# A change to a kernel

A Trainium2 kernel in raw Bass. Each change is traced through the code before it is run; then its result is given, and at the end why.

## The inputs

From the reference program:

~~~python
kernel_name = 'mk_macaron_d2_jaxref_r8_0cad33'
~~~

The reference program's inputs, by name, type and shape:

~~~text
L0_attn_x: float32 [4, 256, 512]
L0_attn_wq: float32 [512, 512]
L0_attn_wk: float32 [512, 128]
L0_attn_wv: float32 [512, 128]
L0_attn_wo: float32 [512, 512]
L0_ffn_gate_w: float32 [8, 512]
L0_ffn_base_w: float32 [512, 512]
L0_ffn_base_b: float32 [512]
L0_ffn_lora_A: float32 [8, 16, 512]
L0_ffn_lora_B: float32 [8, 512, 16]
L1_attn_in_proj_w: float32 [18560, 512]
L1_attn_conv_w: float32 [10240, 1, 4]
L1_attn_conv_b: float32 [10240]
L1_attn_dt_bias: float32 [128]
L1_attn_D: float32 [128]
L1_attn_norm_w: float32 [8192]
L1_attn_out_proj_w: float32 [512, 8192]
L1_ffn_W_gate: float32 [1376, 512]
L1_ffn_W_up: float32 [1376, 512]
L1_ffn_W_down: float32 [512, 1376]
~~~

## The kernel

This version passes the check below. Parts that the changes do not touch are left out, as marked.

~~~python
from contextlib import ExitStack
import numpy as np
import concourse.bass as bass
from concourse import mybir
ALU = mybir.AluOpType
ACT = mybir.ActivationFunctionType
F32 = mybir.dt.float32
F32R = mybir.dt.float32r
BF16 = mybir.dt.bfloat16
AX = mybir.AxisListType
P = 128
B, S, D = 4, 256, 512
# ... lines 13 to 21 left out
NF = -(-F // P)
MH, MP, NG, NST = 128, 64, 8, 128
INTER = MH * MP
TPG = INTER // NG // P
# ... lines 26 to 35 left out
def build(nc, x_in, w0_in, b0_in, lb_in, wqkv_in, wo_in, fa_in, fb_in, ma_in, mb_in, dtw_in, chp_in, cst_in, out):
# ... lines 37 to 128 left out
    gt = place("gt", [P, 2, NT * P], F32)
# ... lines 130 to 143 left out
    sq = place("sq", [P, NT * P], F32)
    sqt = place("sqt", [P, 512], F32)
# ... lines 146 to 196 left out
    m_y, m_yx, m_yg, m_yhi, m_ylo, m_sq, m_ss, m_out, m_osum = (
        sem(n) for n in ("m_y", "m_y_skip", "m_y_gated", "m_y_hi", "m_y_lo", "m_sq", "m_sumsq", "m_out_product",
                         "m_out_summed"))
    m_sqt = sem("m_square")
# ... lines 201 to 212 left out
    B0G = 2 * NF
    B0F = B0G + NG * TPG
# ... lines 215 to 218 left out
    FREE = 2
# ... lines 220 to 246 left out
    def conv_acc(g, c):
        n = conv_index(g, c)
        if n == 0 or n == 1:
            return sq[:, 512 * n:512 * n + 512]
        if n == 2:
            return sqt[:, :]
        if n == 3 or n == 4:
            return gt[:, 1, 512 * (n - 3):512 * (n - 3) + 512]
# ... lines 255 to 270 left out
    def _(sp):
# ... lines 272 to 294 left out
        def load_B(n, src, g=0, per=0):
# ... lines 296 to 298 left out
            elif m >= B0G or per:
                sp.wait_ge(m_out, g * (NT * per // 2) + OB + NT * ((m - B0G) // 2 + 1))
# ... lines 301 to 314 left out
        def mamba_B(i, g):
            src = mb_in[g * TPG + i] if isinstance(g, int) else mb_in[bass.ds(g * TPG + i, 1)].squeeze(0)
            load_B(B0G + i, src, g, TPG)
# ... lines 318 to 369 left out
    def _(pool):
# ... lines 371 to 385 left out
        nc.gpsimd.tensor_scalar(bh[:, :], bh[:, :], 0.5, None, ALU.mult).then_inc(const_b, 1)
        pool.wait_ge(const_b, 1)
        def bias(i, k):
            for t in range(NT + AHEAD - 3):
# ... lines 390 to 398 left out
                if i == 1 and 1 <= t <= 4:
                    lo_A(t - 1)
                if i == 1 and t == 5:
                    lo_B(0)
        bias(0, 0)
        nc.gpsimd.memset(kBD[0][:, :, :, :, :].bitcast(F32), 0.0).then_inc(pads, 1)
        def key_lo(b, j):
            rows = slice(32 * j, 32 * j + 32)
            kk = kBD[b % 2]
            pool.wait_ge(a_kh, 4 * b + j + 1)
            if b or j:
                pool.wait_ge(a_kl, 4 * b + j)
            if b:
                pool.wait_ge(a_p, 16 * (b - 1) + j + 4)
            else:
                pool.wait_ge(pads, 2)
            nc.gpsimd.tensor_tensor(kk[rows, 1, :, j, :], kT[rows, :, b * S:(b + 1) * S],
                                    kk[rows, 0, :, j, :].bitcast(F32), ALU.subtract).then_inc(a_kl, 1)
        layer_rstd(1, 4)
        layer_rstd(1, 5)
        for t in range(NT):
            pool.wait_ge(a_qh, t + 1)
            nc.gpsimd.tensor_tensor(qk[:, t % 2, 0:NH, HD:2 * HD].bitcast(F32R), qs[:, t % 2, :, :],
                                    qk[:, t % 2, 0:NH, 0:HD], ALU.subtract).then_inc(a_ql, 1)
            if AHEAD + 2 <= t + 3 < NT:
                layer_rstd(1, t + 3)
            if t >= 4:
                pool.wait_ge(a_ql, t + 1)
                key_lo(0, t - 4)
                pool.wait_ge(a_kl, t - 3)
        pool.wait_ge(a_proj, NT)
        nc.gpsimd.memset(kBD[1][:, :, :, :, :].bitcast(F32), 0.0).then_inc(pads, 1)
        for n in range(16 * B):
            b, s = n // 16, n % 16
            nk = 1 + s // 8
            pool.wait_ge(a_rc, n + 1)
            if s == 0:
                pool.wait_ge(a_kl, 4)
            elif b + 1 < B and 4 <= s < 8:
                pool.wait_ge(a_kl, 4 * (b + 1) + s - 3)
            sl = probs(n)[:, 0:nk, :, :].rearrange("p c j k -> p j c k")
            r = rc[:, n % RS, :].unsqueeze(2).unsqueeze(3).to_broadcast([P, 4, nk, P])
            nc.gpsimd.tensor_tensor(sl, sl, r, ALU.mult).then_inc(a_p, 1)
            if b + 1 < B and 3 <= s < 7:
                key_lo(b + 1, s - 3)
        def lo_A(n, g=0, per=0):
            pool.wait_ge(A_hi, g * per + n + 1)
            slot = n % SLOTA
            nc.gpsimd.tensor_tensor(wAl[:, slot, :], rawA[:, slot, :], wAh[:, slot, :].bitcast(F32),
                                    ALU.subtract).then_inc(A_lo, 1)
        def lo_B(n, g=0, per=0):
            pool.wait_ge(B_hi, g * per + n + 1)
            slot = n % SLOTB
            nc.gpsimd.tensor_tensor(wBl[:, slot, :], rawB[:, slot, :], wBh[:, slot, :].bitcast(F32),
                                    ALU.subtract).then_inc(B_lo, 1)
        for t in range(3):
            layer_rstd(2, t)
        bias(1, 2)
        def swiglu(i, k, a0, b0):
            steps = ln_steps(i, k)
            layer_rstd(k, AHEAD)
            layer_rstd(k, AHEAD + 1)
            for s in range(2 * NF):
                if s + 2 < 2 * NF or i == 0:
                    lo_A(a0 + 2 * (s + 2))
                    lo_A(a0 + 2 * (s + 2) + 1)
                if s + 1 < 2 * NF:
                    lo_B(b0 + s + 1)
                if s == NF and i == 0:
                    layer_rstd(k + 1, 0)
                    layer_rstd(k + 1, 1)
                if s in steps:
                    kn, t = steps[s]
                    if t % 4 < 2:
                        layer_rstd(kn, t + 2)
        swiglu(0, 3, 0, 0)
        lo_A(A0M + 4)
        lo_A(A0M + 5)
        for t in range(AHEAD, NT):
            layer_rstd(4, t)
# ... lines 479 to 495 stand in the diff
            nc.gpsimd.tensor_tensor(rstd[:, :], ss[:, :], cst[:, C_POW:C_POW + NT],
                                    ALU.pow).then_inc(m_rstd, 1)
# ... lines 498 to 522 stand in the diff
        lo_A(A0G + 5)
        pool.sem_inc(m_sq, FREE)
        pool.sem_inc(m_var, FREE)
        pool.sem_inc(m_rstd, FREE)
        step(0, 0, first=True)
        step(1, 0)
        for g in range(NG - 1):
            for v in range(2, TPG):
                step(v, g)
            step(0, g + 1)
            step(1, g + 1)
        for v in range(2, TPG - 1):
            step(v, NG - 1, last=True)
        finish()
        swiglu(1, 5, A0F, B0F)
    @block.scalar
    def _(act):
        def layer_hi(k, t, bank):
            act.wait_ge(ln_tp, 8 * k + t + 1)
            nc.scalar.activation(xTh[:, :, t * P:(t + 1) * P], ps[:, bank, :].rearrange("p (k t) -> p k t", k=KC),
                                 ACT.Copy).then_inc(ln_hi, 1)
        def normalise(k, t):
            a, n = t % 2, 8 * k + t
            act.wait_ge(ln_shift, SHIFTS[k] + t + 1)
            if n >= 2:
                act.wait_ge(ln_tp, n - 1)
            nc.scalar.activation(work[:, a, :], x[:, t, :], ACT.Identity, bias=bsh[:, a:a + 1],
                                 scale=brs[:, a:a + 1]).then_inc(ln_norm, 1)
        def w0_split(kc):
            act.wait_ge(w0_s[kc], 16)
            nc.scalar.activation(w0h[:, kc, :], w0raw[:, kc, :], ACT.Copy).then_inc(w0_hi, 1)
        def attention_constants():
            nc.scalar.activation(identb[:, :], ident, ACT.Copy).then_inc(act_step, 1)
            for j in range(4):
                nc.scalar.activation(negb[:, j, :], cst[:, C_NEG:C_NEG + P], ACT.Copy).then_inc(act_step, 1)
        w0_split(0)
        normalise(0, 0)
        w0_split(1)
        layer_hi(0, 0, 1)
        w0_split(2)
        w0_split(3)
        normalise(0, 1)
        act.wait_ge(lb_s, 16)
        nc.scalar.activation(lbh[:, :], lb_raw[:, :], ACT.Copy).then_inc(wres_hi, 1)
        def hi_A(n, g=0, per=0):
            act.wait_ge(rawA_s[n % SLOTA], g * (16 * per // SLOTA) + after_slot_fill(n, SLOTA))
            nc.scalar.activation(wAh[:, n % SLOTA, :], rawA[:, n % SLOTA, :], ACT.Copy).then_inc(A_hi, 1)
        def hi_B(n, g=0, per=0):
            act.wait_ge(rawB_s[n % SLOTB], g * (16 * per // SLOTB) + after_slot_fill(n, SLOTB))
            nc.scalar.activation(wBh[:, n % SLOTB, :], rawB[:, n % SLOTB, :], ACT.Copy).then_inc(B_hi, 1)
        def experts(i, k):
            if i == 1:
                normalise(k, 0)
                normalise(k, 1)
                layer_hi(k, 0, 1)
            for t in range(NT + AHEAD - 1):
                layer_hi(*ln_tile(k, t + 1), 1)
                if t + 2 < NT + AHEAD:
                    normalise(*ln_tile(k, t + 2))
                if 0 <= t - 1 < NT:
                    n = 8 * i + t - 1
                    act.wait_ge(l0_lwt, n + 1)
                    if n >= 2:
                        act.wait_ge(l0_lora, n - 1)
                    nc.scalar.activation(lwTh[:, n % 2, :], ps[:, 0, 0:P], ACT.Copy).then_inc(l0_lwhi, 1)
                if 0 <= t < NT:
                    act.wait_ge(l0_max, 8 * i + t + 1)
                    nc.scalar.activation(e2[:, t % 2, :], v8[:, t % 2, 0:1], ACT.Exp, bias=v8[:, t % 2, 1:2],
                                         scale=-1.0).then_inc(l0_exp, 1)
                if i == 0 and t == 1:
                    attention_constants()
                if i == 0 and t == 2:
                    act.wait_ge(wq_s, 16)
                    nc.scalar.activation(wqh[:, :, :], wqraw[:, :, :], ACT.Copy).then_inc(wres_hi, 1)
                if i == 0 and t == 4:
                    act.wait_ge(wo_s, 16)
                    nc.scalar.activation(woh[:, :, :], worh[:, :, :], ACT.Copy).then_inc(wres_hi, 1)
                if i == 1 and 1 <= t <= 4:
                    hi_A(t - 1)
                if i == 1 and t == 5:
# ... lines 603 to 676 left out
                if s + 1 < 2 * NF:
                    hi_B(b0 + s + 1)
                act.wait_ge(f_gu, 2 * n + 1)
                if n >= 2:
                    act.wait_ge(f_h, n - 1)
                nc.scalar.activation(gs[:, n % 2, :], ps[:, 2 * (n % 2), :], ACT.Silu).then_inc(f_g, 1)
                if s in steps:
                    layer_hi(*steps[s], 2 - 2 * (n % 2))
                act.wait_ge(f_h, n + 1)
                if s >= 2:
                    act.wait_ge(m_out, DN[i] + s - 1)
                nc.scalar.activation(hh[:, n % 2, :], hs[:, n % 2, :], ACT.Copy).then_inc(f_hh, 1)
        act.wait_ge(l0_lora, 2 * NT)
        act.wait_ge(chp_s, 16)
        swiglu(0, 3, 0, 0)
        def fetch_params(slot, g):
            if isinstance(g, int):
                px, pbc = chp[:, g * TPG * PX:(g + 1) * TPG * PX], chp[:, CP_BC + g * 2 * PBC:CP_BC + (g + 1) * 2 * PBC]
            else:
                px = chp[:, bass.ds(g * (TPG * PX), TPG * PX)]
                pbc = chp[:, bass.ds(g * (2 * PBC) + CP_BC, 2 * PBC)]
            nc.scalar.activation(gpar[:, slot, 0:TPG * PX], px, ACT.Copy).then_inc(m_par, 1)
            nc.scalar.activation(gpar[:, slot, TPG * PX:], pbc, ACT.Copy).then_inc(m_par, 1)
        def fetch_starts(to, g, n):
            heads = slice(2 * TPG * g, 2 * TPG * g + n) if isinstance(g, int) else bass.ds(g * (2 * TPG), n)
            nc.scalar.activation(to[:, :, :], ctok[:, :, heads], ACT.Copy).then_inc(m_par, 1)
        def param(slot, tile, which):
            at = TPG * PX + tile * PBC + which if tile < 2 else (tile - 2) // 2 * PX + which
            return gpar[:, slot, at:at + 1]
        def conv_start(g, c, slot):
            n = conv_index(g, c)
            act.wait_ge(m_in, chunk_count(g, c))
            if n >= 6:
                act.wait_ge(m_conv, n - 1)
            elif n == 5:
                act.wait_ge(ln_tp, 40)
            nc.scalar.activation(conv_acc(g, c), ps[:, chunk_bank(g, c), :], ACT.Identity,
                                 bias=param(slot, c // 2, 4),
                                 scale=param(slot, c // 2, 3)).then_inc(m_acc, 1)
        def conv_silu(g, c):
            tile, half = c // 2, slice(512 * (c % 2), 512 * (c % 2) + 512)
            act.wait_ge(m_tap, 3 * conv_index(g, c) + 3)
            if tile < 2:
                dst = (bT, cT)[tile][:, half]
                if not (isinstance(g, int) and g == 0):
                    act.wait_ge(m_cb, g * B)
            else:
                v = (tile - 2) // 2
                dst = xc[:, v % 2, half]
                if not (isinstance(g, int) and g * TPG + v < 2):
                    act.wait_ge(m_yg, 2 * (g * TPG + v - 1) + FREE)
            nc.scalar.activation(dst, conv_acc(g, c), ACT.Silu).then_inc(m_conv, 1)
        def gate_silu(g, c):
            v = (c // 2 - 2) // 2
            act.wait_ge(m_in, chunk_count(g, c))
            if not (isinstance(g, int) and g * TPG + v < 2):
                act.wait_ge(m_ylo, 2 * (g * TPG + v - 1) + FREE)
                act.wait_ge(m_sq, 2 * (g * TPG + v - 1) + FREE)
            nc.scalar.activation(gt[:, v % 2, 512 * (c % 2):512 * (c % 2) + 512], ps[:, chunk_bank(g, c), :],
                                 ACT.Silu).then_inc(m_gate, 1)
        def spans(v, g, p):
            k = g * TPG + v
            if k == 0:
                act.wait_ge(m_first[p], 48)
            else:
                act.wait_ge(m_rows[v % 2], 16 * (k // 2 + v % 2))
            for h in range(2):
                for t in range(4 * p, 4 * p + 4):
                    start = ctok[:, t, h:h + 1] if k == 0 else gc1[:, t, h:h + 1] if v == 0 else gc0[:, t, 2 * v + h:2 * v + h + 1]
                    last = nc.scalar.activation(eb[:, v % 2, h, t, :], eb[:, v % 2, h, t, :], ACT.Relu, bias=start,
                                                scale=-1.0)
            last.then_inc(m_neg, 1)
        def decay_exp(v, g, p):
            act.wait_ge(m_neg, 2 * (g * TPG + v) + p + 1)
            e = eb[:, v % 2, :, 4 * p:4 * p + 4, :].rearrange("p h t q -> p h (t q)")
            nc.scalar.activation(e, e, ACT.Exp, scale=-1.0).then_inc(m_exp, 1)
        def y_hi(g, v, p):
            k = g * TPG + v
            act.wait_ge(m_yg, 2 * k + p + 1 + FREE)
            act.wait_ge(m_out, g * (NT * TPG // 2) + OB + NT * (v // 2) - 4 + 4 * p)
# ... lines 757 to 762 stand in the diff
            gate = [c for c in todo if c not in conv]
            slot = 0
            tiles = step_tiles(v, last)
            if v == 0:
                act.wait_ge(m_yhi, 2 * g * TPG + FREE)
            for i in tiles[:len(tiles) // 2]:
                hi_A(A0G + i, g, NA_G)
            if v == 0:
                fetch_params(0, g)
                fetch_starts(gc0, g, 2 * TPG)
                act.wait_ge(m_par, 6 * (g + 1) + 3)
            elif v == TPG - 1:
                slot = 1
                fetch_params(1, g + 1)
                fetch_starts(gc1, g + 1, 2)
                act.wait_ge(m_par, 6 * (g + 1) + 6)
            vn = next_step(v, g)
            conv_start(gn, conv[0], slot)
            spans(*vn, 0)
            conv_start(gn, conv[1], slot)
            for i in tiles[len(tiles) // 2:]:
                hi_A(A0G + i, g, NA_G)
            if len(conv) > 2:
                conv_silu(gn, conv[0])
                conv_start(gn, conv[2], slot)
# ... lines 788 to 794 stand in the diff
                conv_start(gn, conv[5], slot)
                spans(*vn, 1)
                conv_silu(gn, conv[4])
                conv_silu(gn, conv[5])
            else:
                spans(*vn, 1)
# ... lines 801 to 809 stand in the diff
            if v % 2 == 1:
                hi_B(B0G + v + 1, g, TPG)
                hi_B(B0G + v + 2, g, TPG)
        def finish():
            for u in range(4):
# ... lines 815 to 821 stand in the diff
                layer_hi(5, t - 1, YBANK[(t - 1) % 2])
            layer_hi(5, AHEAD - 1, YBANK[(AHEAD - 1) % 2])
        def dt_act(p, i):
            cols = slice(512 * p, 512 * p + 512)
            if i == 0:
                act.wait_ge(m_dtp, p + 1)
                nc.scalar.activation(dts[:, 0, cols], ps[:, (3, 6)[p], :], ACT.Identity,
                                     bias=chp[:, CP_DT:CP_DT + 1]).then_inc(m_dts, 1)
                return
            act.wait_ge(m_dts, 4 * p + i)
            if i == 1:
                nc.scalar.activation(dts[:, 1, cols], dts[:, 0, cols], ACT.Abs).then_inc(m_dts, 1)
            elif i == 2:
                nc.scalar.activation(dts[:, 2, cols], dts[:, 1, cols], ACT.Exp, scale=-1.0).then_inc(m_dts, 1)
            else:
                nc.scalar.activation(dts[:, 1, cols], dts[:, 2, cols], ACT.Ln, bias=1.0).then_inc(m_dts, 1)
        def dt_tokens(p):
            act.wait_ge(m_dtt, p + 1)
            nc.scalar.activation(dtt[:, 4 * p:4 * p + 4, :], ps[:, (7, 6)[p], :].rearrange("p (t h) -> p t h", t=4),
                                 ACT.Copy).then_inc(m_dttok, 1)
        def running_sums(p):
            act.wait_ge(m_cst, p + 1)
            nc.scalar.activation(csf[:, 4 * p:4 * p + 4, :], ps[:, 4, :].rearrange("p (t l) -> p t l", t=4),
                                 ACT.Copy).then_inc(m_csf, 1)
        def token_sums(p):
            act.wait_ge(m_ctt, p + 1)
            nc.scalar.activation(ctok[:, 4 * p:4 * p + 4, :], ps[:, 7, :].rearrange("p (t h) -> p t h", t=4),
                                 ACT.Copy).then_inc(m_ctok, 1)
        def end_decay(p):
            act.wait_ge(m_end, p + 1)
            nc.scalar.activation(wdt[:, 2 * p:2 * p + 2, :],
                                 ps[:, YBANK[p], 0:2 * P].rearrange("p (b h) -> p b h", b=2), ACT.Exp).then_inc(m_u, 1)
        def first_exp(p):
            e = eb[:, 0, :, NT + 2 * p:NT + 2 * p + 2, :].rearrange("p h t q -> p h (t q)")
            nc.scalar.activation(e, e, ACT.Exp)
            decay_exp(0, 0, p)
        fetch_params(1, 0)
        act.wait_ge(m_par, 2)
        conv_start(0, 0, 1)
        hi_A(A0M + 4)
        hi_A(A0M + 5)
        layer_hi(4, 4, 4)
        dt_act(0, 0)
        dt_act(0, 1)
        layer_hi(4, 5, 5)
        dt_act(0, 2)
        conv_start(0, 2, 1)
        layer_hi(4, 6, 4)
        layer_hi(4, 7, 5)
        dt_act(0, 3)
        conv_start(0, 4, 1)
        hi_B(B0G)
        hi_B(B0G + 1)
        dt_tokens(0)
        dt_act(1, 0)
        dt_act(1, 1)
        dt_act(1, 2)
        running_sums(0)
        dt_act(1, 3)
        conv_start(0, 1, 1)
        conv_start(0, 3, 1)
        dt_tokens(1)
        token_sums(0)
        conv_silu(0, 0)
        conv_silu(0, 2)
        conv_start(0, 5, 1)
        running_sums(1)
        conv_silu(0, 4)
        conv_silu(0, 1)
        conv_silu(0, 3)
        gate_silu(0, 6)
        token_sums(1)
        spans(0, 0, 0)
        conv_silu(0, 5)
        gate_silu(0, 7)
        hi_A(A0G + 5)
        end_decay(0)
        end_decay(1)
        first_exp(0)
        spans(0, 0, 1)
# ... lines 902 to 918 left out
    def _(dve):
# ... lines 920 to 933 left out
        def layer_norm(k, t):
# ... lines 935 to 938 left out
            nc.vector.tensor_scalar(work[:, s, :], x[:, t, :], bmv[:, s, 0:1], brs[:, s:s + 1],
                                    ALU.subtract, ALU.mult).then_inc(ln_norm, 1)
        def shift(k, t):
# ... lines 942 to 945 left out
            nc.vector.tensor_scalar(bsh[:, a:a + 1], bmv[:, a, 0:1], brs[:, a:a + 1], -1.0, ALU.mult,
                                    ALU.mult).then_inc(ln_shift, 1)
# ... lines 948 to 962 left out
        def experts(i, k):
# ... lines 964 to 988 left out
            for t in range(NT + AHEAD - 1):
# ... lines 990 to 994 left out
                if 0 <= t - 2 < NT:
# ... lines 996 to 998 left out
                    nc.vector.scalar_tensor_tensor(out=x[:, m, 0:HALF0], in0=ps[:, 2 + m % 3, 0:HALF0], scalar=0.5,
                                                   in1=x[:, m, 0:HALF0], op0=ALU.mult, op1=ALU.add)
                    nc.vector.scalar_tensor_tensor(out=x[:, m, HALF0:D], in0=ps[:, 5 + m % 3, 0:D - HALF0], scalar=0.5,
                                                   in1=x[:, m, HALF0:D], op0=ALU.mult,
# ... lines 1003 to 1008 left out
                if 0 <= t < NT:
# ... lines 1010 to 1019 left out
                    nc.vector.tensor_scalar(dn[:, s, 0:1], e2[:, s, :], 1.0, 0.5, ALU.add, ALU.mult)
                    link(nc.vector.tensor_scalar(oh[:, s, 1, :], iota, i8f[:, s, 1:2], e2[:, s, :],
                                                 ALU.is_equal, ALU.mult))
# ... lines 1023 to 1026 left out
                    nc.vector.scalar_tensor_tensor(
# ... lines 1028 to 1030 left out
                        op0=ALU.mult, op1=ALU.mult).then_inc(l0_lw, 1)
        dve.wait_ge(cst_in_s, 16)
        experts(0, 0)
        def rope(t):
# ... lines 1035 to 1042 left out
            for m, (h0, nh) in enumerate(((0, 24), (24, 16))):
# ... lines 1044 to 1047 left out
                nc.vector.tensor_tensor(t1, src, cos.unsqueeze(1).to_broadcast([P, nh, HD]), ALU.mult)
                for o in range(2):
                    last = nc.vector.tensor_tensor(
                        rs[:, h0:h0 + nh, 8 * o:8 * o + 8], src[:, :, 8 - 8 * o:16 - 8 * o],
                        sin[:, 8 * o:8 * o + 8].unsqueeze(1).to_broadcast([P, nh, 8]), ALU.mult)
# ... lines 1053 to 1059 left out
        def attention():
# ... lines 1061 to 1079 left out
            for n in range(N + LAG + 4):
                if n < N:
# ... lines 1082 to 1089 left out
                    nc.vector.tensor_scalar(nm[:, n % 2, :], mx[:, n % 2, :], -HD ** -0.5, None,
                                            ALU.mult).then_inc(a_nm, 1)
# ... lines 1092 to 1116 left out
        def swiglu(i, k):
# ... lines 1118 to 1123 left out
            for s in range(2 * NF):
# ... lines 1125 to 1132 left out
                nc.vector.tensor_tensor(hs[:, n % 2, :], ps[:, 2 * (n % 2) + 1, :], gs[:, n % 2, :],
                                        ALU.mult).then_inc(f_h, 1)
# ... lines 1135 to 1149 left out
                if s % NF == NF - 1 and (i, s) != (0, 2 * NF - 1):
                    dve.wait_ge(m_out, DN[i] + s + 1)
                    for q in range(4):
                        t = 4 * (s // NF) + q
                        nc.vector.scalar_tensor_tensor(out=x[:, t, :], in0=ps[:, 4 + q, :], scalar=0.5, in1=x[:, t, :],
                                                       op0=ALU.mult, op1=ALU.add).then_inc(x_new, 1)
# ... lines 1156 to 1166 left out
        def taps(g, c, which=(1, 2, 3)):
# ... lines 1168 to 1170 left out
            for j in which:
# ... lines 1172 to 1175 left out
                nc.vector.scalar_tensor_tensor(out=acc[:, :, j:S], in0=src[:, :, 0:S - j],
                                               scalar=param(g, c // 2, 3 - j), in1=acc[:, :, j:S],
                                               op0=ALU.mult, op1=ALU.add).then_inc(m_tap, 1)
        def mask_cb(g, b):
# ... lines 1180 to 1182 left out
            nc.vector.tensor_tensor(cbD[:, 2 * b:2 * b + 2, :], same, tri.unsqueeze(1).to_broadcast([P, 2, P]), ALU.mult)
            nc.vector.tensor_copy(cbO[:, b, :], ps[:, bank, P:2 * P]).then_inc(m_cbm, 1)
        def scale_x(v, g, p):
# ... lines 1186 to 1189 left out
            nc.vector.tensor_tensor(xdt[:, 4 * p:4 * p + 4, :].rearrange("p t (h d) -> p t h d", h=2), src,
                                    dtt[:, 4 * p:4 * p + 4, h].unsqueeze(3).to_broadcast([P, 4, 2, MP]), ALU.mult)
            nc.vector.tensor_tensor(xo[:, 2 * p:2 * p + 2, :].rearrange("p t (h d) -> p t h d", h=2), src[:, 0:4:2],
                                    wdt[:, 2 * p:2 * p + 2, h].unsqueeze(3).to_broadcast([P, 2, 2, MP]),
                                    ALU.mult).then_inc(m_xdt, 1)
        def decay_off(v, g, p):
# ... lines 1196 to 1205 left out
            nc.vector.tensor_tensor(e, e, w.unsqueeze(1).to_broadcast([P, 2, 2 * P]), ALU.mult)
        def decay(v, g, p):
# ... lines 1208 to 1210 left out
            nc.vector.tensor_tensor(e, e, w.unsqueeze(1).to_broadcast([P, 2, 4 * P]), ALU.mult).then_inc(m_s, 1)
        def skip(g, v, p):
            k = 2 * (g * TPG + v) + p
            half = slice(512 * p, 512 * p + 512)
            dve.wait_ge(m_y, k + 1 + FREE)
            nc.vector.scalar_tensor_tensor(out=xc[:, v % 2, half], in0=xc[:, v % 2, half],
                                           scalar=param(g, 2 + 2 * v, 5), in1=ps[:, YBANK[p], :], op0=ALU.mult,
                                           op1=ALU.add).then_inc(m_yx, 1)
        def gate(g, v, p):
            k = 2 * (g * TPG + v) + p
            half = slice(512 * p, 512 * p + 512)
            dve.wait_ge(m_yx, k + 1 + FREE)
            dve.wait_ge(m_gate, k + 1)
            nc.vector.tensor_tensor(gt[:, v % 2, half], xc[:, v % 2, half], gt[:, v % 2, half],
                                    ALU.mult).then_inc(m_yg, 1)
        def y_lo(g, v, p):
            half = slice(512 * p, 512 * p + 512)
            dve.wait_ge(m_yhi, 2 * (g * TPG + v) + p + 1 + FREE)
            nc.vector.scalar_tensor_tensor(out=yTl[:, v % 2, half], in0=gt[:, v % 2, half],
                                           scalar=param(g, 2 + 2 * v, 6), in1=yTh[:, v % 2, half].bitcast(F32),
                                           op0=ALU.mult, op1=ALU.subtract).then_inc(m_ylo, 1)
        def update(g, t):
# ... lines 1233 to 1235 left out
            nc.vector.scalar_tensor_tensor(out=x[:, t, :], in0=oacc[:, t, :], scalar=rstd[:, t:t + 1],
                                           in1=x[:, t, :], op0=ALU.mult, op1=ALU.add).then_inc(x_new, 1)
# ... lines 1238 to 1250 left out
        def mean_square(g, bank):
            dve.wait_ge(m_ss, g + 1 + FREE)
            nc.vector.tensor_scalar(ss[:, :], ps[:, bank, 0:NT], 1.0 / GROUP, EPS, ALU.mult,
                                    ALU.add).then_inc(m_var, 1)
        def last_mean_square(p):
            dve.wait_ge(m_ss, NG + p + FREE)
            nc.vector.tensor_scalar(ss[:, 4 * p:4 * p + 4], ps[:, SBANK[p], 0:4], 1.0 / GROUP, EPS, ALU.mult,
# ... lines 1258 to 1337 left out
        def add_down(t):
            nc.vector.scalar_tensor_tensor(out=x[:, t, :], in0=ps[:, t, :], scalar=0.5, in1=x[:, t, :],
                                           op0=ALU.mult, op1=ALU.add).then_inc(x_new, 1)
# ... lines 1341 to 1347 left out
        def decay_rate(p):
            dve.wait_ge(m_dttok, p + 1)
            rows = slice(4 * p, 4 * p + 4)
            nc.vector.tensor_tensor(dA[:, rows, :], dtt[:, rows, :],
                                    cst[:, C_A:C_A + MH].unsqueeze(1).to_broadcast([P, 4, MH]),
                                    ALU.mult).then_inc(m_dA, 1)
        def end_weights(p):
            dve.wait_ge(m_u, p + 1)
            nc.vector.tensor_tensor(wdt[:, 2 * p:2 * p + 2, :], wdt[:, 2 * p:2 * p + 2, :],
                                    dtt[:, 4 * p:4 * p + 4:2, :], ALU.mult).then_inc(m_wdt, 1)
# ... lines 1358 to 1387 left out
        dve.sem_inc(m_yg, FREE)
# ... lines 1389 to 1413 left out
    def _(pe):
# ... lines 1415 to 1432 left out
        def experts(i, k):
# ... lines 1434 to 1449 left out
            for t in range(-1, NT + AHEAD - 1):
# ... lines 1451 to 1453 left out
                if 0 <= t < NT:
# ... lines 1455 to 1462 left out
                    for n, (a, w, kc) in enumerate(passes):
# ... lines 1464 to 1475 left out
                        for half in range(2):
                            last = mm(ps[:, (2, 5)[half] + t % 3, 0:HALF0], a[kc],
                                      w[:, kc, half * HALF0:(half + 1) * HALF0], n == 0, n == len(passes) - 1)
# ... lines 1479 to 1583 left out
        def swiglu(i, k, a0, b0):
# ... lines 1585 to 1590 left out
            for s in range(2 * NF + 1):
                n = 2 * NF * i + s
                if s < 2 * NF:
                    half = s // NF
                    if s % NF == 0:
                        pe.wait_ge(ln_lo, 8 * k + 4 + 4 * half)
# ... lines 1597 to 1601 left out
                    for u in range(2):
# ... lines 1603 to 1605 left out
                        cols = slice(512 * half, 512 * half + 512)
# ... lines 1607 to 1628 left out
        def in_chunk(g, c):
            tile, half = c // 2, c % 2
# ... lines 1631 to 1654 left out
            cols = slice(512 * half, 512 * half + 512)
# ... lines 1656 to 1698 left out
        def out_products(v, g, half):
            k, j = g * TPG + v, v // 2
            nb = [(B0G + v - 1) % SLOTB, (B0G + v) % SLOTB]
            if half == 0:
                pe.wait_ge(B_lo, B0G + g * TPG + v + 1)
            pe.wait_ge(m_ylo, 2 * k + half + 1 + FREE)
            for t in range(4 * half, 4 * half + 4):
# ... lines 1706 to 1720 left out
        def sum_squares(g, bank):
            pe.wait_ge(m_sq, 2 * TPG * (g + 1) + FREE)
            pe.wait_ge(m_osum, 32 * g + 24 + 6 + FREE)
            for t in range(NT):
                last = mm(ps[:, bank, t:t + 1], sq[:, t * P:(t + 1) * P], ones, True, True)
# ... lines 1726 to 1749 left out
        def last_out(t, vs):
            cols = slice(t * P, (t + 1) * P)
            nb = [(B0G + v) % SLOTB for v in vs]
            return product(ps[:, FBANK[t], :], [yTh[:, v % 2, cols] for v in vs], [yTl[:, v % 2, cols] for v in vs],
                           [wBh[:, q, :] for q in nb], [wBl[:, q, :] for q in nb], vs[0] == TPG - 2, vs[-1] == TPG - 1)
        def last_squares(p):
            pe.wait_ge(m_sq, 2 * TPG * NG - 1 + p + FREE)
# ... lines 1757 to 1760 left out
            for t in range(4):
                last = mm(ps[:, SBANK[p], t:t + 1], sq[:, (4 * p + t) * P:(4 * p + t + 1) * P], ones, True, True)
            last.then_inc(m_ss, 1)
        def finish():
            g, v = NG - 1, TPG - 1
            k, osum = g * TPG + v, 32 * (NG - 1) + 24 + FREE
            pe.wait_ge(B_lo, B0G + k)
# ... lines 1768 to 1779 left out
            pe.wait_ge(B_lo, B0G + k + 1)
# ... lines 1781 to 1943 left out
~~~

## The check

Each version is built for the chip and then run in the instruction-level simulator with its race detector on. The run must end, and the outputs must be finite and agree with the reference within bounds. A version can fail by a data race, a semaphore race, a deadlock, NaN or inf, wrong values, a read of memory that it has not written, or a refusal by the build. The simulator fills memory that was never written with NaN and refuses most reads of bytes that still belong to an earlier tile.

## Change 1, to the kernel above

~~~diff
--- before.py
+++ after.py
@@ -479,17 +479,13 @@
         lo_B(B0G)
         lo_B(B0G + 1)
         def square(v, g, p):
-            pool.wait_ge(m_yg, 2 * (g * TPG + v) + p + 1 + FREE)
             half = slice(512 * p, 512 * p + 512)
-            y = gt[:, v % 2, half]
+            pool.wait_ge(m_sqt, 2 * (g * TPG + v) + p + 1)
             if v == 0:
                 pool.wait_ge(m_ss, g + FREE)
-                nc.gpsimd.tensor_tensor(sq[:, half], y, y, ALU.mult).then_inc(m_sq, 1)
+                nc.gpsimd.tensor_copy(sq[:, half], sqt[:, :]).then_inc(m_sq, 1)
             else:
-                k = g * 2 * (TPG - 1) + 2 * (v - 1) + p + 1
                 pool.wait_ge(m_sq, 2 * (g * TPG + v) + p + FREE)
-                nc.gpsimd.tensor_tensor(sqt[:, :], y, y, ALU.mult).then_inc(m_sqt, 1)
-                pool.wait_ge(m_sqt, k)
                 nc.gpsimd.tensor_tensor(sq[:, half], sq[:, half], sqt[:, :], ALU.add).then_inc(m_sq, 1)
         def rstd_of(g):
             pool.wait_ge(m_var, g + 1 + FREE)
@@ -498,25 +494,25 @@
         def step(v, g, last=False, first=False):
             for i in step_tiles(v, last):
                 lo_A(A0G + i, g, NA_G)
-            if v % 2 == 1:
-                lo_B(B0G + v + 1, g, TPG)
-                lo_B(B0G + v + 2, g, TPG)
             if v == 0 and not first:
                 rstd_of(g - 1)
             square(v, g, 0)
             square(v, g, 1)
+            if v % 2 == 1:
+                lo_B(B0G + v + 1, g, TPG)
+                lo_B(B0G + v + 2, g, TPG)
         def last_rstd(p):
             pool.wait_ge(m_var, NG + p + FREE)
             tiles = slice(4 * p, 4 * p + 4)
             nc.gpsimd.tensor_tensor(rstd[:, tiles], ss[:, tiles], cst[:, C_POW:C_POW + 4],
                                     ALU.pow).then_inc(m_rstd, 1)
         def finish():
+            square(TPG - 1, NG - 1, 0)
+            last_rstd(0)
+            square(TPG - 1, NG - 1, 1)
             for u in range(4):
                 lo_A(A0F + u)
             lo_B(B0F)
-            square(TPG - 1, NG - 1, 0)
-            last_rstd(0)
-            square(TPG - 1, NG - 1, 1)
             for t in range(AHEAD):
                 layer_rstd(5, t)
             last_rstd(1)
@@ -757,6 +753,11 @@
             half = slice(512 * p, 512 * p + 512)
             nc.scalar.activation(yTh[:, v % 2, half], gt[:, v % 2, half], ACT.Copy,
                                  scale=param(0, 2 + 2 * v, 6)).then_inc(m_yhi, 1)
+        def y_square(g, v, p):
+            k = 2 * (g * TPG + v) + p
+            act.wait_ge(m_yg, k + 1 + FREE)
+            act.wait_ge(m_sq, k + FREE)
+            nc.scalar.activation(sqt[:, :], gt[:, v % 2, 512 * p:512 * p + 512], ACT.Square).then_inc(m_sqt, 1)
         def step(v, g, last=False, first=False):
             gn, todo = step_chunks(v, g, last)
             conv = [c for c in todo if c < 4 or (c // 2) % 2 == 0]
@@ -788,7 +789,9 @@
                 conv_silu(gn, conv[1])
                 conv_start(gn, conv[3], slot)
                 y_hi(g, v, 0)
+                y_square(g, v, 0)
                 y_hi(g, v, 1)
+                y_square(g, v, 1)
                 conv_silu(gn, conv[2])
                 conv_start(gn, conv[4], slot)
                 conv_silu(gn, conv[3])
@@ -801,9 +804,11 @@
                 conv_silu(gn, conv[0])
                 conv_silu(gn, conv[1])
                 y_hi(g, v, 0)
+                y_square(g, v, 0)
             gate_silu(gn, gate[0])
             if len(conv) == 2:
                 y_hi(g, v, 1)
+                y_square(g, v, 1)
             gate_silu(gn, gate[1])
             decay_exp(*vn, 0)
             decay_exp(*vn, 1)
@@ -815,7 +820,9 @@
                 hi_A(A0F + u)
             hi_B(B0F)
             y_hi(NG - 1, TPG - 1, 0)
+            y_square(NG - 1, TPG - 1, 0)
             y_hi(NG - 1, TPG - 1, 1)
+            y_square(NG - 1, TPG - 1, 1)
             normalise(5, 0)
             for t in range(1, AHEAD):
                 normalise(5, t)
~~~

### Trace

1. The hunks, in order.
 - Pool `square`: the `m_yg` wait and the read of `gt` go. A wait on `m_sqt` for 2(g*TPG+v)+p+1 comes in. At v == 0 the product becomes `tensor_copy(sq[:, half], sqt)`. For v > 0 only the add into `sq` remains.
 - Pool `step`: the two `lo_B` calls move behind the squares.
 - Pool `finish`: the squares and `last_rstd(0)` move ahead of `lo_A(A0F+u)` and `lo_B(B0F)`.
 - ACT: new `y_square`, reading `gt`, writing `sqt`, incrementing `m_sqt`, waiting on `m_yg` and `m_sq`.
 - ACT `step`, both branches, and `finish`: `y_square` follows each `y_hi`.

2. Constants. INTER = 8192, so TPG = 8192/8/128 = 8; NG = 8. Square number k = 2(8g+v)+p runs from 0 to 127. FREE = 2.

3. Do the counts of the handshake agree? `y_square` waits `m_sq` >= k+2, then increments `m_sqt` to k+1. Pool waits `m_sqt` >= k+1, then increments `m_sq` to k+3.
 - k = 0: `pool.sem_inc(m_sq, FREE)` gives 2, ACT passes, `m_sqt` = 1, Pool copies, `m_sq` = 3.
 - k = 1: ACT needs 3, which is there.
 - g = 3, v = 4, p = 1: k = 57; ACT needs 59, which Pool's square 56 supplies; Pool needs `m_sqt` 58.
 - k = 127: ACT needs 129, from square 126; the last `m_sq` is 130.
 The old formula with TPG-1 skipped v == 0, where nothing incremented `m_sqt`. Now all 128 do, and the new formula counts them all.

4. Can one `m_sqt` wait be met by another increment? The Pool increment of `m_sqt` is removed with its wait, so ACT is the only printed incrementer, and each increment waits for the previous consumption. The counter cannot run ahead.

5. Is `sqt` raced? ACT rewrites it only after `m_sq` says that Pool's previous read completed; Pool reads it only after the Square completed. The prologue also uses it: `if n == 2: return sqt[:, :]`. There ACT writes, the DVE taps modify, and `conv_silu` on ACT reads after `m_tap` reaches 3n+3. The first `y_square` comes later on ACT, whose queue the Trainium skill's PSUM page calls strict FIFO, and after an `m_yg` that needs the gated product of tile 0. The taps are finished by the wait that `conv_silu` made. No overlap is left.

6. Is `sq` raced? At v == 0 the copy still waits `m_ss` >= g+2, so the previous group's `sum_squares` has read it. The prior Pool add into the same half is complete too: `m_sqt` k+1 implies that ACT saw `m_sq` k+2. For v > 0 the add waits `m_sq` >= k+2 itself, so the copy or add two squares earlier has landed. `conv_acc` 0 and 1 lie in `sq` and are read by `conv_silu` on ACT before the first Square.

7. Is `gt` still protected? `gate_silu` overwrites gt[v%2] after `m_sq` >= 2(k_tile-1)+2, meaning the squares of the tile two back were consumed. The reader is now ACT itself, earlier in its queue. The DVE product into `gt` waits `m_gate`, behind that. `y_square` waits for `m_yg` k+1+2, so the product is there before the Square reads it. Pool no longer reads `gt`, so the removed `m_yg` wait protects nothing else on Pool.

8. Are the operands legal? Square from SBUF F32 [128, 512] to SBUF F32 is an ACTIVATE function on the ScalarE page. `tensor_copy` on GpSimd is SBUF to SBUF, 512 columns each. No PSUM is touched by Pool. `sqt` and `sq` are both placed as F32 and hold the same product as before, with `sq` still written by Pool.

9. Can ACT and Pool now block each other in an odd step? ACT step v: `hi_A`, `y_hi` 0, `y_square` 0, `y_hi` 1, `y_square` 1, ..., `hi_B`. `y_square` 1 needs Pool square 0. Pool step v: `lo_A`, square 0, square 1, `lo_B`. The `lo_A` calls need `hi_A` of the same step, all issued before `y_hi`. `lo_B` needs `hi_B` at the end of ACT's step, and it now stands behind both squares. In the old position the cycle would close: `lo_B` waiting on `hi_B`, `hi_B` behind `y_square` 1, that behind Pool square 0, that behind `lo_B`. The move removes it.

10. Is `lo_B` too late for PE? `out_products` at odd v uses weights v-1 and v and waits `B_lo` for v; those were split in step v-2. In step 5 of the last group, weights 6 and 7 are split, which `finish` waits for as B0G+64. `lo_B(B0F)` is the 65th past B0G and none of the printed waits in `finish` asks for it.

11. Pool `finish`: square 126 needs ACT's `y_square` 0, then `last_rstd(0)` needs `m_var`, fed by PE's `last_squares(0)`, which waits `m_sq` 127+2. Square 126 gives 129, so it is served. ACT's `y_square` 127 also needs only 129, so ACT is not held by `last_rstd(0)`. Pool's `lo_A(A0F+u)` follows; ACT's `hi_A(A0F+u)` and `hi_B(B0F)` stand before its `y_hi`, so they do not wait for Pool.

12. The group boundary, v == 0 with g > 0. Pool does `rstd_of(g-1)` before square 0, so `m_var` needs DVE's `mean_square(g-1)`, after PE's `sum_squares(g-1)`. ACT now stops at `y_square(g,0,1)` for Pool square 16g. Does that chain need later ACT work? `sum_squares(g-1)` needs `m_sq` 16g+2, which step 7's squares give, and `m_osum` from the out products of tile 7. `y_hi(g,0,1)` stands before the stop and itself waits for all of those products, so PE has made them. Behind the stop on ACT are `gate_silu(gate[1])` and `decay_exp` of the next step. A cycle needs DVE to place `decay` of step 1, or PE to place work needing that gate bank, ahead of the mean square.

13. How tight was this already? In step 1 `gate_silu` for tile 2 waits `m_sq` 2(8g+1)+2, the squares of tile 0, hence already `rstd_of(g-1)`. ACT therefore depended on the mean square by step 1; the new stop is under one step earlier. The DVE and PE step orders are left out, so this place cannot be closed by a printed line.

14. Weighing. Counts, buffers, operands and the odd-step order all close. The riskiest new access is the Square's write of `sqt`, closed by `act.wait_ge(m_sq, k + FREE)`. The residual danger is a hang at the group boundary if DVE reaches the next decay before `mean_square`. No printed line shows that order, so the forecast is a pass with deadlock as the alternative.

Verdict before the run: it passes the check (chance of passing: 72 in 100).

### Result

The version passed the check. It also gave the right result on a Trainium2 chip.

## Why change 1 passed

A near version deadlocked:

~~~text
DeadlockException: Deadlock detected!
simulate(): machine quiescent with 32 timeline(s) still parked — deadlock:
  core 0 I-10088: parked on SemWait { wait: SyncWait { sync_type: semaphore, id: 205, ant_name: Some("m_exp"), wait_mode: sem_ge_imm, wait_value: Some(5), wait_reg: None }, receive_overhead_ns: 7 }
  core 0 I-1543: parked on SemWait { wait: SyncWait { sync_type: semaphore, id: 176, ant_name: Some("wB_hi"), wait_mode: sem_ge_imm, wait_value: Some(25), wait_reg: None }, receive_overhead_ns: 35 }
[cut]
~~~

From that version to this one:

~~~diff
--- before.py
+++ after.py
@@ -495,11 +495,11 @@
             for i in step_tiles(v, last):
                 lo_A(A0G + i, g, NA_G)
-            if v % 2 == 1:
-                lo_B(B0G + v + 1, g, TPG)
-                lo_B(B0G + v + 2, g, TPG)
             if v == 0 and not first:
                 rstd_of(g - 1)
             square(v, g, 0)
             square(v, g, 1)
+            if v % 2 == 1:
+                lo_B(B0G + v + 1, g, TPG)
+                lo_B(B0G + v + 2, g, TPG)
         def last_rstd(p):
             pool.wait_ge(m_var, NG + p + FREE)
@@ -508,10 +508,10 @@
                                     ALU.pow).then_inc(m_rstd, 1)
         def finish():
+            square(TPG - 1, NG - 1, 0)
+            last_rstd(0)
+            square(TPG - 1, NG - 1, 1)
             for u in range(4):
                 lo_A(A0F + u)
             lo_B(B0F)
-            square(TPG - 1, NG - 1, 0)
-            last_rstd(0)
-            square(TPG - 1, NG - 1, 1)
             for t in range(AHEAD):
                 layer_rstd(5, t)
~~~

The rule: ACT and Pool each run their own queue in order, as the Trainium skill's PSUM page says, so no wait may stand ahead of work that its own release needs.

The riskiest place is Pool's `step` at odd v. On ACT, `y_square(g, v, 1)` waits `act.wait_ge(m_sq, k + FREE)`, while `hi_B(B0G + v + 1, g, TPG)` and `decay_exp(*vn, 0)` stand behind it. The passing version puts `square(v, g, 0)` and `square(v, g, 1)` ahead of the `lo_B` calls.

In the near version `lo_B` comes first. At v = 1, g = 0 it waits for B0G+3. The message's wait on `wB_hi` for 25 fits that with B0G = 22, a value that the printed lines do not give. ACT's k = 3 then needs `m_sq` 5, but step 0 left it at 4, and the square that adds one is behind `lo_B`. The parked `m_exp` wait for 5 is for the first `decay_exp` of tile 2, which is also behind that stop on ACT. The pairing is likely; the message names neither engine, and its list is cut.

The kernel before the change had `lo_B` first safely: Pool computed the squares itself after `m_yg`, and ACT had no same-step wait on them. The reordering in `finish` is not needed by the printed lines: ACT's `hi_A(A0F + u)` and `hi_B(B0F)` precede its `y_hi` there (not run alone).

The trace in hindsight. The forecast was right. Step 9 decided it: it found the exact cycle that the near version ran into and the move that removes it. Steps 12 and 13 left open whether DVE reaches a later `decay` before `mean_square`, and rested on left-out DVE and PE orders; step 13 also took from the unprinted `step_chunks` which step gates tile 2. The simulator pass settles that this boundary does not hang there, and the right result on the chip agrees for that run.

To carry over. When work moves to another engine with a handshake per item, check at each step that neither queue places a wait on the other's later work ahead of the item that the other is waiting for; here `lo_B` ahead of `square` was such a wait.
